# A change to a kernel

A Trainium2 kernel in raw Bass. Each change is traced through the code before it is run; then its result is given, and at the end why.

## The inputs

From the reference program:

~~~python
kernel_name = 'mk_xattn_seq_d2_seqx_r8_bd6df9'
~~~

The reference program's inputs, by name, type and shape:

~~~text
x: float32 [4, 256, 256]
ctx_2048: float32 [4, 512, 256]
L0_xattn_w_q: float32 [256, 256]
L0_xattn_w_k: float32 [256, 256]
L0_xattn_w_v: float32 [256, 256]
L0_xattn_w_o: float32 [256, 256]
L0_xattn_alpha: float32 []
L1_xattn_ln1_scale: float32 [256]
L1_xattn_ln1_offset: float32 [256]
L1_xattn_wq1: float32 [256, 2048]
L1_xattn_bq1: float32 [2048]
L1_xattn_wk1: float32 [256, 2048]
L1_xattn_bk1: float32 [2048]
L1_xattn_wv1: float32 [256, 2048]
L1_xattn_bv1: float32 [2048]
L1_xattn_wo1: float32 [2048, 256]
L1_xattn_bo1: float32 [256]
L1_xattn_bias_k1: float32 [1, 1, 16, 128]
L1_xattn_bias_v1: float32 [1, 1, 16, 128]
L1_xattn_ln2_scale: float32 [256]
L1_xattn_ln2_offset: float32 [256]
L1_xattn_wq2: float32 [256, 2048]
L1_xattn_bq2: float32 [2048]
L1_xattn_wk2: float32 [256, 2048]
L1_xattn_bk2: float32 [2048]
L1_xattn_wv2: float32 [256, 2048]
L1_xattn_bv2: float32 [2048]
L1_xattn_wo2: float32 [2048, 256]
L1_xattn_bo2: float32 [256]
L1_xattn_bias_k2: float32 [1, 1, 16, 128]
L1_xattn_bias_v2: float32 [1, 1, 16, 128]
L1_xattn_ln_mlp_scale: float32 [256]
L1_xattn_ln_mlp_offset: float32 [256]
L1_xattn_w_fc1: float32 [256, 1024]
L1_xattn_b_fc1: float32 [1024]
L1_xattn_w_fc2: float32 [1024, 256]
L1_xattn_b_fc2: float32 [256]
~~~

## The kernel

This version passes the check below. Parts that the changes do not touch are left out, as marked.

~~~python
from contextlib import ExitStack
import concourse.bass as bass
from concourse import mybir
F32 = mybir.dt.float32
F32R = mybir.dt.float32r
ALU = mybir.AluOpType
ACT = mybir.ActivationFunctionType
AX_X = mybir.AxisListType.X
P = 128
B, LQ, D = 4, 256, 256
T = 512
HEADS, DH = 16, 128
F = 1024
QT = LQ // P
DC = D // P
TC = T // P
FC = F // P
PAIRS = HEADS // 2
# ... lines 19 to 22 left out
SCALE = float(DH) ** -0.5
WK, WQ, WV, WO = range(4)
HI, LO = 0, 1
PASSES = ((HI, LO), (LO, HI), (HI, HI))
BQ, BK, BV, BIAS_K, BIAS_V, LN_G, LN_O, FC1_B = 0, 16, 32, 48, 64, 80, 82, 84
# ... lines 28 to 40 stand in the diff
    FILL = {name: n for n, name in enumerate(fill_order)}
    NF0 = len(fill_order)
    MLP_FILL = NF0 + 2 * 5 * B * PAIRS - 5
    MLP_ORDER = [1, 0, 2, 3]
    def unit(l, r, k):
# ... lines 46 to 54 stand in the diff
    LAST_AT = [LOOP_AT[l] + PER_PAIR[l] * (PAIRS - 1) for l in range(2)]
    def use0(what):
        return USES0.index(what)
    def use_last(l, what):
        return LAST_AT[l] + LAST[l].index(what)
    def use_out(l, r, b):
        if isinstance(r, int) and r == PAIRS - 1:
            return use_last(l, f"out{b}")
        return r * PER_PAIR[l] + (LOOP_AT[l] + (b + 1 if l == 0 and b else b))
    def use_ra(r):
        return use_last(0, "ra") if isinstance(r, int) else r * PER_PAIR[0] + (LOOP_AT[0] + 1)
    USES = LAST_AT[1] + len(LAST[1])
    with ExitStack() as ctx:
        def sb(name, shape, dt=F32):
            return ctx.enter_context(nc.sbuf_tensor(name, shape, dt))
        def ps(name, shape):
            return ctx.enter_context(nc.psum_tensor(name, shape, F32))
        def sem(name):
            return ctx.enter_context(nc.semaphore(name))
# ... lines 74 to 77 left out
        out_ps = ps("out_ps", [P, 512])
        down_ps = [[out_ps[:, 0:D], scores[:, 0, 0:D]], [mix_ps[:, 0:D], scores[:, 1, 0:D]]]
        cT = sb("cT", [P, 2, DC, B * T], F32R)
        hT = sb("hT", [P, 2, DC, B * LQ], F32R)
# ... lines 82 to 96 left out
        wbS = sb("wbS", [P, 2, 2, DC, HEADS], F32R)
# ... lines 98 to 111 left out
        h_full = sb("h_full", [P, DC, LQ])
# ... lines 113 to 115 left out
        ident = sb("ident", [P, P])
        ones = sb("ones", [P, P])
        b2_row = sb("b2_row", [P, D])
        bo_row = sb("bo_row", [P, 2, D])
# ... lines 120 to 125 stand in the diff
        r_full = sb("r_full", [P, D])
        wb_two = sb("wb_two", [P, DC, 2])
        p_pair = sb("p_pair", [P, B * QT, 2])
        act_bias = sb("act_bias", [P, 2, 2])
        nsb = sb("nsb", [P, B * QT, HEADS])
# ... lines 131 to 140 left out
        minus_half = sb("minus_half", [P, QT])
        rstd = sb("rstd", [P, QT])
        d_w0 = [sem(f"d_w0_{i}") for i in range(4)]
# ... lines 144 to 150 stand in the diff
        d_out = sem("d_out")
        fill_done, fill_hi, fill_lo = sem("fill_done"), sem("fill_hi"), sem("fill_lo")
        scores_done, max_ready, shift_ready, exp_done = sem("scores_done"), sem("max_ready"), sem("shift_ready"), sem("exp_done")
        act_bias_ready, eb_ready, zsum_ready, rz_ready, norm_done = sem("act_bias_ready"), sem("eb_ready"), sem("zsum_ready"), sem("rz_ready"), sem("norm_done")
        pt_done, pt_hi, pt_lo = sem("pt_done"), sem("pt_hi"), sem("pt_lo")
        mix_done, mix_hi, mix_lo = sem("mix_done"), sem("mix_hi"), sem("mix_lo")
        out_done, out_free = sem("out_done"), sem("out_free")
        w_ready = [sem(f"w_ready_{n}") for n in "kqvo"]
        split_hi = [sem(f"split_hi_{n}") for n in "kqvo"]
        w0_hi, w0_ready = sem("w0_hi"), sem("w0_ready")
        nat_hi, nat_ready = sem("nat_hi"), sem("nat_ready")
        consts_ready = sem("consts_ready")
        pool_chain, chain = sem("pool_chain"), sem("dve_chain")
        var_ready, rstd_ready, xn_ready, hT_ready = (sem(n) for n in ("var_ready", "rstd_ready", "xn_ready", "hT_ready"))
        nsb_ready, pb_ready, pbT_hi, pbT_ready = sem("nsb_ready"), sem("pb_ready"), sem("pbT_hi"), sem("pbT_ready")
        vec_ready, rt_ready, wb_used, wb_ready = sem("vec_ready"), sem("rt_ready"), sem("wb_used"), sem("wb_ready")
        wb_products, wb_pairs, r_ready = sem("wb_products"), sem("wb_pairs"), sem("r_ready")
        mlp_hi, mlp_ready = sem("mlp_hi"), sem("mlp_ready")
        down_done, result_ready = sem("down_done"), sem("result_ready")
# ... lines 170 to 180 left out
        def _(sp):
            ctx_dram = A["ctx_2048"].rearrange("b (c p) d -> b p c d", p=P)
            def load_w0(w):
                sp.dma_start(w_raw[:, w], w0_dram[w].rearrange("(c p) n -> p c n", p=P)).then_inc(d_w0[w], 16)
            def load_pair(l, w, r):
                sp.dma_start(w_raw[:, w], pair_dram(l, w, r)).then_inc(d_w[w], 16)
            sp.dma_start(nat_raw[:, 0], ctx_dram[0]).then_inc(d_nat[0], 16)
            load_w0(WQ)
            load_w0(WK)
            sp.dma_start(x[:], A["x"].rearrange("b (t p) d -> p (b t) d", p=P)).then_inc(d_x, 16)
# ... lines 191 to 197 stand in the diff
                for name, at in rows:
                    v = stage_dram(l, name)
                    if len(v.shape) == 4:
# ... lines 201 to 203 left out
                    sp.dma_start(vec_raw[at:at + HEADS, l, :], v).then_inc(d_vec, 16)
                for v, at in ((A[f"L1_xattn_ln{l+1}_scale"], LN_G), (A[f"L1_xattn_ln{l+1}_offset"], LN_O)):
                    sp.dma_start(vec_raw[at:at + DC, l, :], v.rearrange("(c k) -> c k", k=P)).then_inc(d_vec, 16)
            for v, at, n in ((A["L1_xattn_b_fc1"], FC1_B, FC), (A["L1_xattn_ln_mlp_scale"], FC1_B + FC, DC),
                             (A["L1_xattn_ln_mlp_offset"], FC1_B + FC + DC, DC)):
                sp.dma_start(vec_raw[at:at + n, 0, :], v.rearrange("(c k) -> c k", k=P)).then_inc(d_vec, 16)
            def ctx_batch(b):
                sp.wait_ge(fill_done, FILL[f"cT{b-2}1"] + 1)
                sp.wait_ge(nat_ready, b - 1)
                sp.dma_start(nat_raw[:, b % 2], ctx_dram[b]).then_inc(d_nat[b % 2], 16)
            ctx_batch(2)
            sp.wait_ge(w0_ready, 3)
# ... lines 216 to 220 left out
            def heads_of_wq(l, first, n):
                cols = bass.ds(first * DH, n * DH)
                sp.dma_start(ck_wq[:, :, 0:n * DH], wq_cols[l][:, :, cols]).then_inc(d_wq, 16)
                sp.dma_start(ck_bk[:, 0:n * DH], bk_cols[l][cols].partition_broadcast(P)).then_inc(d_bk, 16)
            def heads_of_wo(l, first, n):
                sp.dma_start(ck_wo[:, 0:n, :], wo_rows[l][:, bass.ds(first, n), :]).then_inc(d_wo, 16)
            heads_of_wq(0, 0, CHUNK_H)
            heads_of_wo(0, 0, CHUNK_H)
            sp.wait_ge(fill_done, FILL["WoT"] + 1)
            load_pair(0, WO, 0)
            ctx_batch(3)
            sp.dma_start(b2_row[:], A["L1_xattn_b_fc2"].partition_broadcast(P)).then_inc(d_small, 16)
            for l in range(2):
                sp.dma_start(bo_row[0:1, l, :], stage_dram(l, "bo").rearrange("(a n) -> a n", a=1)).then_inc(d_small, 16)
            for n in range(1, CHUNKS):
                sp.wait_ge(wb_used, n)
                heads_of_wq(0, n * CHUNK_H, CHUNK_H)
                sp.wait_ge(fill_done, FILL[f"RA{n-1}"] + 1)
                heads_of_wo(0, n * CHUNK_H, CHUNK_H)
            sp.wait_ge(wb_used, CHUNKS)
            heads_of_wq(1, 0, 2)
            sp.wait_ge(fill_done, FILL[f"RA{CHUNKS-1}"] + 1)
            heads_of_wo(1, 0, 2)
            def next_pair(l, r, ln, rn):
                for w in (WK, WQ, WV, WO):
                    sp.wait_ge(w_ready[w], r + (PAIRS * l + 1))
                    load_pair(ln, w, rn)
            with sp.Fori(0, PAIRS - 1) as r:
                next_pair(0, r, 0, r + 1)
                sp.wait_ge(wb_used, r + (CHUNKS + 1))
                heads_of_wq(1, r * 2 + 2, 2)
                sp.wait_ge(out_done, use_ra(r) + 1)
                heads_of_wo(1, r * 2 + 2, 2)
            next_pair(0, PAIRS - 1, 1, 0)
            sp.dma_start(w1_raw, A["L1_xattn_w_fc1"].rearrange("(c p) f -> p c f", p=P)).then_inc(d_mlp[0], 16)
            with sp.Fori(0, PAIRS - 1) as r:
                next_pair(1, r, 1, r + 1)
            for w in range(4):
                sp.wait_ge(w_ready[w], 2 * PAIRS)
            sp.dma_start(w2_raw, A["L1_xattn_w_fc2"].rearrange("(c p) n -> p c n", p=P)).then_inc(d_mlp[1], 16)
            out_dram = A["out"].rearrange("b (t p) d -> b p t d", p=P)
            for n, b in enumerate(MLP_ORDER):
                sp.wait_ge(result_ready, n + 1)
                sp.dma_start(out_dram[b], x[:, QT * b:QT * (b + 1), :]).then_inc(d_out, 16)
            sp.wait_ge(d_out, 16 * B)
        @block.gpsimd
        def _(pool):
# ... lines 268 to 277 left out
            nc.gpsimd.memset(ones[:], 1.0).then_inc(consts_ready, 1)
# ... lines 279 to 281 left out
            def split(hi, lo, raw, hi_sem, hi_count, done_sem):
                one = (ones[:, 0:1] if len(raw.shape) == 2 else ones[:, 0:1].rearrange("p (a b) -> p a b", a=1)).broadcast_to(raw.shape)
                nc.gpsimd.tensor_tensor(hi, raw, one, ALU.mult).then_inc(hi_sem, 1)
# ... lines 285 to 354 left out
        def _(act):
# ... lines 356 to 364 left out
            def pair_bias(l, r):
                both = vecT[:, l, 0:2 * HEADS].rearrange("p (w h) -> p w h", w=2)
                nc.scalar.activation(act_bias[:], both[:, :, bass.ds(r * 2, 2)], ACT.Copy).then_inc(act_bias_ready, 1)
            def startup_fill(name):
                f = FILL[name]
                pj = proj[f % 2]
                halves = pj[:].rearrange("p (a n) -> p a n", a=2)
                b = int(name[2]) if name[0] in "xc" else 0
                if name == "vec":
                    ins = hi_copy(f, vecT[:], pj[:, 0:2 * P].rearrange("p (a n) -> p a n", a=2))
                elif name == "M":
                    ins = hi_copy(f, mS[:, HI], halves)
                elif name[:2] == "xT":
                    ins = hi_copy(f, hT[:, HI, :, b * LQ:(b + 1) * LQ], halves)
                elif name[:2] == "cT":
                    ins = hi_copy(f, cT[:, HI, int(name[3]), b * T:(b + 1) * T], pj[:])
                elif name == "WoT":
                    ins = hi_copy(f, w0S[:, HI, WO], halves)
                elif name == "N":
                    ins = hi_copy(f, nS[:, HI], halves)
                elif name[0] == "G":
                    ins = hi_copy(f, gS[:, HI], halves)
                elif name[:2] == "RA":
# ... lines 388 to 393 stand in the diff
                    return step_fill_hi(f, {"K0": 0, "Q": 1, "K1": 2, "Va": 3, "Vb": 4}[name], 0, 0, 0, f % 2)
                ins.then_inc(fill_hi, 1)
            def step_fill_hi(f, kind, l, r, b, bank):
                pj = proj[bank]
                if kind in (0, 2):
                    h = kind // 2
                    ins = hi_biased(f, l, r, [(kT[:, HI, h], pj[:], (1, h))])
                elif kind == 1:
                    ins = hi_biased(f, l, r, [(qT[:, HI, h], pj[:, h * LQ:(h + 1) * LQ], (0, h)) for h in range(2)])
                else:
                    c = 2 * (kind - 3)
                    ins = hi_copy(f, vS[:, HI, b % 2, c:c + 2], pj[:].rearrange("p (c n) -> p c n", c=2))
                ins.then_inc(fill_hi, 1)
            def probsT_hi(u):
                for j in range(2):
                    act.wait_ge(pt_done, u * 2 + (j + 1))
                    nc.scalar.activation(probsT[:, HI, 2 * j:2 * j + 2], probsT_ps[:, 2 * j:2 * j + 2], ACT.Copy).then_inc(pt_hi, 1)
            def mix_hi_copy(u, dst, src):
                act.wait_ge(mix_done, u + 1)
                nc.scalar.activation(dst, src, ACT.Copy).then_inc(mix_hi, 1)
            def exps0(b):
                act.wait_ge(shift_ready, b + 1)
                for t in range(QT):
                    nc.scalar.activation(probs[:, t], scores[:, t], ACT.Exp, bias=shift[:, t:t + 1], scale=SCALE0,
                                         accum_out=z[:, t:t + 1]).then_inc(exp_done, 1)
# ... lines 419 to 431 left out
            def ln_full(n, use, l):
                act.wait_ge(out_done, use + 1)
                if n:
                    act.wait_ge(hT_ready, n)
# ... lines 436 to 440 left out
                ins.then_inc(out_free, 1)
            def mlp_gelu(n):
                f = n % FC
                act.wait_ge(fill_done, MLP_FILL + n + 1)
                if n >= 2:
                    act.wait_ge(fill_lo, MLP_FILL + n - 1)
                nc.scalar.activation(gelu_full[:, n % 2], proj[(MLP_FILL + n) % 2][:], ACT.Gelu,
                                     bias=vecT[:, 0, FC1_B + f:FC1_B + f + 1]).then_inc(fill_hi, 1)
            def ctx_hi(b):
                act.wait_ge(d_nat[b % 2], 16 * (b // 2 + 1))
                if b >= 2:
                    act.wait_ge(mix_done, b - 1)
                nc.scalar.activation(nat[:, b % 2, HI], nat_raw[:, b % 2], ACT.Copy).then_inc(nat_hi, 1)
            def w0_copy(w):
                act.wait_ge(d_w0[w], 16)
                nc.scalar.activation(w0S[:, HI, w], w_raw[:, w], ACT.Copy).then_inc(w0_hi, 1)
# ... lines 457 to 476 stand in the diff
                        pair_bias(0, 0)
# ... lines 478 to 484 stand in the diff
            startup_fill("RB0")
            def body(l, r, nxt):
                last = isinstance(r, int)
                for k in range(UNITS):
# ... lines 489 to 497 left out
                    def mix_out():
                        mix_hi_copy(u, mixT[:, HI, h], mix_ps[:, 0:LQ])
                        if last and h == 1:
                            act.wait_ge(out_done, use_last(l, f"pbT{b}") + 1)
                            nc.scalar.activation(pbT[:, HI], out_ps[:, 0:LQ], ACT.Copy).then_inc(pbT_hi, 1)
# ... lines 503 to 534 left out
        def _(dve):
# ... lines 536 to 548 left out
            def startup_fill(name):
                f = FILL[name]
                pj = proj[f % 2]
                halves = pj[:].rearrange("p (a n) -> p a n", a=2)
                b = int(name[2]) if name[0] in "xc" else 0
                if name == "vec":
                    dve.wait_ge(fill_hi, f + 1)
                    for l in range(2):
                        v = vecT[:, l]
                        nc.vector.tensor_copy(vt2[:, l, :, 0], v[:, BV:BV + HEADS])
                        nc.vector.tensor_tensor(vt2[:, l, :, 1], v[:, BIAS_V:BIAS_V + HEADS], v[:, BV:BV + HEADS], ALU.subtract)
                        ins = nc.vector.tensor_tensor(bqk[:, l], v[:, BQ:BQ + HEADS], v[:, BIAS_K:BIAS_K + HEADS], ALU.mult)
                elif name == "M":
                    ins = lo_sub(f, mS[:, LO], halves, mS[:, HI])
                elif name[:2] == "xT":
                    ins = lo_sub(f, hT[:, LO, :, b * LQ:(b + 1) * LQ], halves, hT[:, HI, :, b * LQ:(b + 1) * LQ])
                elif name[:2] == "cT":
                    c = int(name[3])
                    ins = lo_sub(f, cT[:, LO, c, b * T:(b + 1) * T], pj[:], cT[:, HI, c, b * T:(b + 1) * T])
                elif name == "WoT":
                    ins = lo_sub(f, w0S[:, LO, WO], halves, w0S[:, HI, WO])
                elif name == "N":
                    ins = lo_sub(f, nS[:, LO], halves, nS[:, HI])
                elif name[0] == "G":
                    ins = lo_sub(f, gS[:, LO], halves, gS[:, HI])
                elif name[:2] == "RA":
                    c = int(name[2])
                    dve.wait_ge(fill_hi, f + 1)
                    half = pj[:, 0:DC * CHUNK_H * 2].rearrange("p (c h v) -> p c h v", c=DC, v=2)[:, :, :, 1]
                    ins = nc.vector.tensor_copy(rt_raw[:, 0, 1, :, c * CHUNK_H:(c + 1) * CHUNK_H], half)
                elif name[:2] == "RB":
                    dve.wait_ge(fill_hi, f + 1)
                    ins = r_split(0)
                else:
                    return step_fill_lo(f, {"K0": 0, "Q": 1, "K1": 2, "Va": 3, "Vb": 4}[name], 0, 0, 0, f % 2)
                ins.then_inc(fill_lo, 1)
            def wb_chunk(c):
                dve.wait_ge(d_wq, 16 * (c + 1))
                dve.wait_ge(d_bk, 16 * (c + 1))
                for i in range(DC):
                    ins = nc.vector.tensor_tensor(ck_wq[:, i], ck_wq[:, i], ck_bk[:], ALU.mult)
                link(ins)
                nc.vector.reduce_sum(wb_full[:, 0, :, c * CHUNK_H:(c + 1) * CHUNK_H],
                                     ck_wq[:].rearrange("p c (h k) -> p c h k", k=DH), AX_X).then_inc(wb_used, 1)
                if c == CHUNKS - 1:
                    dve.wait_ge(wb_used, c + 1)
                    split(wbS[:, HI, 0], wbS[:, LO, 0], wb_full[:, 0]).then_inc(wb_ready, 1)
            def wb_pair(r):
                dve.wait_ge(d_wq, r * 16 + 16 * (CHUNKS + 1))
                dve.wait_ge(d_bk, r * 16 + 16 * (CHUNKS + 1))
                for i in range(DC):
                    ins = nc.vector.tensor_tensor(ck_wq[:, i, 0:PW], ck_wq[:, i, 0:PW], ck_bk[:, 0:PW], ALU.mult)
# ... lines 601 to 603 left out
                dve.wait_ge(wb_used, r + (CHUNKS + 1))
                nc.vector.tensor_tensor(wb_full[:, 1, :, bass.ds(r * 2, 2)], wb_two[:], wb_two[:], ALU.max).then_inc(wb_pairs, 1)
            def ra_pair(r):
                dve.wait_ge(out_done, use_ra(r) + 1)
                src = out_ps[:, 0:DC * 4].rearrange("p (c h v) -> p c h v", c=DC, v=2)
                for v in range(2):
                    ins = nc.vector.tensor_scalar(rt_raw[:, 1, v, :, bass.ds(r * 2, 2)], src[:, :, :, v], 1.0, None, ALU.mult)
                ins.then_inc(out_free, 1)
            def r_columns(l):
                dve.wait_ge(consts_ready, 5)
# ... lines 614 to 620 stand in the diff
                pj = proj[bank]
                if kind in (0, 2):
                    h = kind // 2
                    ins = lo_sub(f, kT[:, LO, h], pj[:], kT[:, HI, h], vecT[:, l, bass.ds(r * 2 + (BK + h), 1)])
                elif kind == 1:
                    for h in range(2):
                        ins = lo_sub(f, qT[:, LO, h], pj[:, h * LQ:(h + 1) * LQ], qT[:, HI, h], vecT[:, l, bass.ds(r * 2 + (BQ + h), 1)])
                else:
                    c = 2 * (kind - 3)
                    ins = lo_sub(f, vS[:, LO, b % 2, c:c + 2], pj[:].rearrange("p (c n) -> p c n", c=2), vS[:, HI, b % 2, c:c + 2])
                ins.then_inc(fill_lo, 1)
# ... lines 632 to 643 left out
            def shift0(b):
                maxima(b)
                nc.vector.tensor_scalar(shift[:], mx[:], -SCALE0, None, ALU.mult).then_inc(shift_ready, 1)
            def shifts(l, r, k):
                b, h = k // 2, k % 2
                maxima(unit(l, r, k))
                nc.vector.scalar_tensor_tensor(shift[:].rearrange("p (t a) -> p t a", a=1),
                                               mx[:].rearrange("p (t a) -> p t a", a=1), -SCALE,
                                               nsb[:, QT * b:QT * (b + 1), bass.ds(r * 2 + h, 1)],
                                               ALU.mult, ALU.min).then_inc(shift_ready, 1)
            def sums(l, r, k):
                u = unit(l, r, k)
                dve.wait_ge(eb_ready, u - B + 1)
                for t in range(QT):
                    if t:
                        dve.wait_ge(exp_done, u * 2 + 2)
                    nc.vector.tensor_tensor(zsum[:, t:t + 1], z[:, t:t + 1], eb[:, t:t + 1], ALU.add).then_inc(zsum_ready, 1)
# ... lines 661 to 666 left out
            def add_out(use, b):
                dve.wait_ge(out_done, use + 1)
                xb = x[:, QT * b:QT * (b + 1)]
                nc.vector.tensor_tensor(xb, out_ps[:].rearrange("p (t n) -> p t n", t=QT), xb, ALU.add).then_inc(out_free, 1)
            def ln_stats(use, b):
                dve.wait_ge(out_free, use + 1)
# ... lines 673 to 678 left out
                nc.vector.tensor_scalar(var[:], mv[:, :, 1], EPS, None, ALU.add).then_inc(var_ready, 1)
            def ln_x(n, b, mlp=False):
                dve.wait_ge(rstd_ready, n + 1)
                for t in range(QT):
                    ins = nc.vector.tensor_scalar(xn[:, t], x[:, QT * b + t], mv[:, t, 0:1], rstd[:, t:t + 1], ALU.subtract, ALU.mult)
                ins.then_inc(xn_ready, 1)
                if mlp:
                    for t in range(QT):
                        nc.vector.tensor_tensor(x[:, QT * b + t], x[:, QT * b + t], b2_row[:], ALU.add)
            def ln_split(use, b):
# ... lines 689 to 699 stand in the diff
            def w0_sub(n, w):
                dve.wait_ge(w0_hi, n + 1)
                nc.vector.tensor_tensor(w0S[:, LO, w], w_raw[:, w], w0S[:, HI, w].bitcast(F32), ALU.subtract).then_inc(w0_ready, 1)
            def sums0(b):
                dve.wait_ge(exp_done, 2 * b + 2)
                link(nc.vector.reciprocal(rz0[:, b], z[:]))
                link(nc.vector.tensor_scalar(rz0[:, b], rz0[:, b], alpha[:], None, ALU.mult))
            w0_sub(0, WQ)
            w0_sub(1, WK)
            for name in first_fills:
                startup_fill(name)
            shift0(0)
# ... lines 712 to 729 stand in the diff
                use = use0(f"delta{b}")
                dve.wait_ge(out_done, use + 1)
                for t in range(QT):
                    xt = x[:, QT * b + t]
# ... lines 734 to 752 stand in the diff
                    b, h = k // 2, k % 2
                    u = unit(l, r, k)
                    to = (l, r, b + 1) if b < B - 1 else (nxt + (0,) if nxt else None)
                    after = (l, r, k + 1) if k < UNITS - 1 else (nxt + (0,) if nxt else None)
                    if h == 0 and b:
                        add_out(use_out(l, r, b - 1), b - 1)
                        if last:
                            ln_stats(use_last(l, f"out{b - 1}"), b - 1)
# ... lines 761 to 770 left out
                    if h == 0:
                        fill(0)
                        sums(*after)
                        if l == 0 and k == 2:
                            wb_pair(r)
                            ra_pair(r)
# ... lines 777 to 788 stand in the diff
                            if b:
                                ln_split(use_last(l, f"lnT{b - 1}"), b - 1)
                            pair_weights(l, r, b, b + 1)
# ... lines 792 to 794 left out
                        mix_lo_sub(u, mixT[:, LO, h], mix_ps[:, 0:LQ], mixT[:, HI, h])
                        if last:
                            dve.wait_ge(pbT_hi, B * l + b + 1)
                            nc.vector.tensor_tensor(pbT[:, LO], out_ps[:, 0:LQ], pbT[:, HI].bitcast(F32), ALU.subtract).then_inc(out_free, 1)
# ... lines 799 to 802 left out
            for l in range(2):
                with dve.Fori(0, PAIRS - 1) as r:
                    body(l, r, (l, r + 1))
                body(l, PAIRS - 1, (1, 0) if l == 0 else None)
# ... lines 807 to 819 stand in the diff
                mlp_split(n)
            def result(n):
                b = MLP_ORDER[n]
                dve.wait_ge(down_done, n + 1)
                for t in range(QT):
                    xt = x[:, QT * b + t]
                    ins = nc.vector.tensor_tensor(xt, down_ps[b % 2][t], xt, ALU.add)
                ins.then_inc(result_ready, 1)
            ln_split(use_last(1, f"lnT{B - 1}"), B - 1)
# ... lines 829 to 836 left out
        def _(pe):
            def product(out, pairs):
                n = len(pairs) * len(PASSES)
                i = 0
                for a, b_ in pairs:
                    for s, t in PASSES:
                        ins = nc.tensor.matmul(out, a(s), b_(t), start=(i == 0), stop=(i == n - 1))
                        i += 1
                return ins
            def fill_bank(f):
                if isinstance(f, int) and f < 2:
                    return
                pe.wait_ge(fill_lo, f - 1)
            def startup_fill(name):
                f = FILL[name]
                pj = proj[f % 2]
# ... lines 853 to 873 left out
                elif name == "WoT":
                    pe.wait_ge(d_w0[WO], 16)
                    for v in range(DC):
                        for o in range(DC):
                            ins = nc.tensor.transpose(pj[:, (v * DC + o) * P:(v * DC + o + 1) * P], w_raw[:, WO, o, v * P:(v + 1) * P], ident[:])
                elif name == "N":
                    pe.wait_ge(w0_ready, 3)
                    pe.wait_ge(fill_lo, FILL["WoT"] + 1)
                    for i in range(DC):
                        ins = product(pj[:, i * D:(i + 1) * D],
                                      [(lambda s, v=v: w0S[:, s, WV, v, i * P:(i + 1) * P], lambda s, v=v: w0S[:, s, WO, v]) for v in range(DC)])
                elif name[0] == "G":
                    b = int(name[1])
                    pe.wait_ge(fill_lo, max(FILL["M"], FILL[f"xT{b}"]) + 1)
                    for j in range(DC):
                        ins = product(pj[:, j * LQ:(j + 1) * LQ],
                                      [(lambda s, i=i: mS[:, s, i, j * P:(j + 1) * P], lambda s, i=i: hT[:, s, i, b * LQ:(b + 1) * LQ]) for i in range(DC)])
                elif name[:2] == "RA":
                    ck, l = int(name[2]), 0
                    pe.wait_ge(d_wo, 16 * (ck + 1))
                    for c in range(DC):
# ... lines 895 to 905 stand in the diff
                pj = proj[bank]
                if wait:
                    fill_bank(f)
# ... lines 909 to 912 left out
                if kind in (0, 2):
                    h = kind // 2
                    ins = product(pj[:], [(lambda s, c=c: wS[:, s, WK, c, h * DH:(h + 1) * DH], lambda s, c=c: cT[:, s, c, b * T:(b + 1) * T]) for c in range(DC)])
                elif kind == 1:
                    for h in range(2):
                        ins = product(pj[:, h * LQ:(h + 1) * LQ],
                                      [(lambda s, c=c: wS[:, s, WQ, c, h * DH:(h + 1) * DH], lambda s, c=c: hT[:, s, c, b * LQ:(b + 1) * LQ]) for c in range(DC)])
# ... lines 920 to 925 left out
            def unit_scores(l, r, k, ready):
                h = k % 2
                u = unit(l, r, k)
                pe.wait_ge(fill_lo, ready + 1)
# ... lines 930 to 941 left out
            def mix(l, r, k, ready):
# ... lines 943 to 945 left out
                if ready is not None:
                    pe.wait_ge(fill_lo, ready + 1)
# ... lines 948 to 956 left out
            def step_out(l, r, b):
                last = isinstance(r, int)
# ... lines 959 to 961 left out
                use = use_out(l, r, b)
                pe.wait_ge(out_free, use)
                for t in range(QT):
                    terms = [(lambda s, h=h: mixT[:, s, h, t * P:(t + 1) * P], lambda s, h=h: wS[:, s, WO, h]) for h in range(2)]
                    if last:
                        if l:
                            pe.wait_ge(r_ready, 1)
                        terms.append((lambda s: pbT[:, s, t * P:(t + 1) * P], lambda s: rS[:, s, l]))
                    ins = product(out_ps[:, t * D:(t + 1) * D], terms)
                ins.then_inc(out_done, 1)
            def ln_transposes(n, use):
                pe.wait_ge(xn_ready, n + 1)
                pe.wait_ge(out_free, use)
                for c in range(DC):
                    for t in range(QT):
                        ins = nc.tensor.transpose(out_ps[:, (c * QT + t) * P:(c * QT + t + 1) * P], xn[:, t, c * P:(c + 1) * P], ident[:])
                ins.then_inc(out_done, 1)
            def bias_logits(n, use, l, b):
# ... lines 980 to 996 stand in the diff
                    ins = product(scores[:, t], [(lambda s, j=j: gS[:, s, j, t * P:(t + 1) * P], lambda s, j=j: cT[:, s, j, b * T:(b + 1) * T])
                                                 for j in range(DC)])
                ins.then_inc(scores_done, 1)
            pe.wait_ge(consts_ready, 5)
            for name in first_fills:
                startup_fill(name)
            scores0(0)
            for name in second_fills:
                startup_fill(name)
            for b in range(B):
# ... lines 1007 to 1010 left out
                for name in slot_fills[b]:
# ... lines 1012 to 1016 left out
                for i in range(DC):
                    ins = product(mix_ps[:, i * LQ:(i + 1) * LQ],
                                  [(lambda s, c=c: nat[:, b % 2, s, c, i * P:(i + 1) * P], lambda s, c=c: probsT[:, s, c]) for c in range(TC)])
                ins.then_inc(mix_done, 1)
                if b:
                    ln_transposes(b - 1, use0(f"lnT{b-1}"))
                pe.wait_ge(mix_lo, b + 1)
                pe.wait_ge(fill_lo, FILL["N"] + 1)
                if b:
                    pe.wait_ge(out_free, use0(f"delta{b}"))
                for t in range(QT):
# ... lines 1028 to 1043 stand in the diff
                for c in range(DC):
                    for h in range(2):
                        at = (c * 2 + h) * 2
                        v = vt2[:, 1, bass.ds(r * 2 + h, 1), :].rearrange("p a v -> p (a v)")
                        ins = nc.tensor.matmul(out_ps[:, at:at + 2], ck_wo[:, h, c * P:(c + 1) * P], v, start=True, stop=True)
                ins.then_inc(out_done, 1)
            def up(n):
# ... lines 1051 to 1057 left out
                if f == 0:
                    pe.wait_ge(hT_ready, 8 + 2 * half + 2)
# ... lines 1060 to 1068 left out
            def body(l, r, nxt):
                last = isinstance(r, int)
                for k in range(UNITS):
# ... lines 1072 to 1086 left out
                    if h == 0:
                        fill(0)
                        if l == 0 and k == 2:
# ... lines 1090 to 1097 stand in the diff
                    else:
                        fill(3)
                        mix(l, r, k, None)
                        if last:
                            pe.wait_ge(out_free, use_last(l, f"pbT{b}"))
                            pe.wait_ge(pb_ready, (PAIRS - 1 + B) * l + PAIRS + b)
                            for t in range(QT):
                                ins = nc.tensor.transpose(out_ps[:, t * P:(t + 1) * P], p_bias[:, QT * b + t], ident[:])
                            ins.then_inc(out_done, 1)
                        fill(4)
                        step_out(l, r, b)
            for l in range(2):
                with pe.Fori(0, PAIRS - 1) as r:
                    body(l, r, (l, r + 1))
                body(l, PAIRS - 1, (1, 0) if l == 0 else None)
                n = 4 * (l + 1) + B - 1
                if l == 1:
# ... lines 1115 to 1129 stand in the diff
                if i == 0:
                    pe.wait_ge(out_free, USES)
                for f in range(FC):
                    if i == 1:
                        pe.wait_ge(fill_lo, MLP_FILL + f + 1)
# ... lines 1135 to 1137 left out
            for f in range(FC + 2):
                if f < FC:
                    up(FC + f)
                if f >= 2:
                    pe.wait_ge(fill_lo, MLP_FILL + FC + f - 1)
# ... lines 1143 to 1170 left out
~~~

## The check

Each version is built for the chip and then run in the instruction-level simulator with its race detector on. The run must end, and the outputs must be finite and agree with the reference within bounds. A version can fail by a data race, a semaphore race, a deadlock, NaN or inf, wrong values, a read of memory that it has not written, or a refusal by the build. The simulator fills memory that was never written with NaN and refuses most reads of bytes that still belong to an earlier tile.

## Change 1, to the kernel above

~~~diff
--- before.py
+++ after.py
@@ -28,13 +28,13 @@
 CHUNK_H = 4
 CHUNKS = HEADS // CHUNK_H
 def startup_fills():
-    first = ["xT0", "cT00", "cT01", "M", "G0"]
-    second = ["xT1", "cT10", "cT11", "G1"]
-    slots = []
-    for b in range(B):
-        ahead = [f"xT{b+2}", f"cT{b+2}0", f"cT{b+2}1", f"G{b+2}"] if b < B - 2 else []
-        slots.append((["vec", "WoT", "N"] if b == 0 else []) + ahead + [[], ["K0", "K1"], ["Va", "Vb", "RA0"], ["RA1", "RA2"]][b])
-    tail = ["Q", "RA3", "RB0"]
+    first = ["xT0", "cT00", "M", "cT01", "xT1", "G0", "cT10"]
+    second = ["G1", "cT11", "WoT"]
+    slots = [["xT2", "cT20", "cT21", "N", "G2", "vec"],
+             ["xT3", "cT30", "cT31", "G3", "K0", "K1", "RA0"],
+             ["Va", "Vb", "RA1", "Q"],
+             ["RA2"]]
+    tail = ["RA3", "RB0"]
     return first, second, slots, tail, first + second + sum(slots, []) + tail
 def xattn_kernel(nc, A):
     first_fills, second_fills, slot_fills, tail_fills, fill_order = startup_fills()
@@ -46,9 +46,10 @@
         return r * UNITS + (B + UNITS * PAIRS * l + k)
     def step_fill(l, r, b, f):
         return r * (5 * B) + (NF0 + 5 * B * PAIRS * l + 5 * b + f - 5)
-    USES0 = ["delta0", "lnT0", "delta1", "lnT1", "delta2", "lnT2", "delta3", "sb0", "sb1", "sb2", "lnT3", "sb3"]
-    LAST = [["pbT0", "out0", "ra", "lnT0", "pbT1", "out1", "sb0", "lnT1", "pbT2", "out2", "sb1", "lnT2",
-             "pbT3", "out3", "sb2", "lnT3", "sb3", "rb"],
+    USES0 = ["delta0", "lnT0", "delta1", "lnT1", "delta2", "lnT2", "delta3",
+             "sbT0", "sb0", "sbT1", "sb1", "lnT3", "sbT2", "sb2", "sbT3", "sb3"]
+    LAST = [["pbT0", "out0", "ra", "lnT0", "pbT1", "out1", "sbT0", "sb0", "lnT1",
+             "pbT2", "out2", "sbT1", "sb1", "lnT2", "pbT3", "out3", "sbT2", "rb", "sb2", "lnT3", "sbT3", "sb3"],
             ["pbT0", "out0", "lnT0", "pbT1", "out1", "lnT1", "pbT2", "out2", "lnT2", "pbT3", "out3", "lnT3"]]
     PER_PAIR = [B + 1, B]
     LOOP_AT = [len(USES0), len(USES0) + PER_PAIR[0] * (PAIRS - 1) + len(LAST[0])]
@@ -120,6 +121,8 @@
         alpha = sb("alpha", [P, 1])
         vt2 = sb("vt2", [P, 2, HEADS, 2])
         bqk = sb("bqk", [P, 2, HEADS])
+        bqk_sum = sb("bqk_sum", [HEADS, 2])
+        logits = sb("logits", [HEADS, LQ])
         wb_full = sb("wb_full", [P, 2, DC, HEADS])
         rt_raw = sb("rt_raw", [P, 2, 2, DC, HEADS])
         rt = sb("rt", [P, DC, P])
@@ -144,7 +147,7 @@
         d_nat = [sem(f"d_nat{i}") for i in range(2)]
         d_x = sem("d_x")
         d_vec = sem("d_vec")
-        d_small = sem("d_small")
+        d_small, d_alpha = sem("d_small"), sem("d_alpha")
         d_mlp = [sem(f"d_mlp_fc{i}") for i in (1, 2)]
         d_wq, d_wo, d_bk = sem("d_ck_wq"), sem("d_ck_wo"), sem("d_ck_bk")
         d_w = [sem(f"d_w_{n}") for n in "kqvo"]
@@ -191,7 +194,7 @@
             sp.dma_start(nat_raw[:, 1], ctx_dram[1]).then_inc(d_nat[1], 16)
             load_w0(WV)
             load_w0(WO)
-            sp.dma_start(alpha[:], A["L0_xattn_alpha"].partition_broadcast(P)).then_inc(d_small, 16)
+            sp.dma_start(alpha[:], A["L0_xattn_alpha"].partition_broadcast(P)).then_inc(d_alpha, 16)
             sp.wait_ge(consts_ready, 5)
             rows = [("bq", BQ), ("bk", BK), ("bv", BV), ("bias_k", BIAS_K), ("bias_v", BIAS_V)]
             for l in range(2):
@@ -388,6 +391,8 @@
                     c = int(name[2])
                     half = pj[:, 0:DC * CHUNK_H * 2].rearrange("p (c h v) -> p c h v", c=DC, v=2)[:, :, :, 0]
                     ins = hi_copy(f, rt_raw[:, 0, 0, :, c * CHUNK_H:(c + 1) * CHUNK_H], half)
+                    if c == 0:
+                        ins = nc.scalar.activation(bqk_sum[:], pj[0:HEADS, 32:34], ACT.Copy)
                 elif name[:2] == "RB":
                     ins = hi_copy(f, r_full[:], pj[:, 0:D])
                 else:
@@ -457,20 +462,18 @@
             ctx_hi(0)
             w0_copy(WQ)
             w0_copy(WK)
-            for name in first_fills:
+            for name in first_fills + second_fills[:1]:
                 startup_fill(name)
-            for name in second_fills:
+            exps0(0)
+            for name in second_fills[1:]:
                 startup_fill(name)
             w0_copy(WV)
-            exps0(0)
             ctx_hi(1)
             for b in range(B):
                 probsT_hi(b)
-                if b < B - 1:
-                    exps0(b + 1)
-                if b in (1, 2):
-                    ctx_hi(b + 1)
-                for name in slot_fills[b]:
+                for n, name in enumerate(slot_fills[b]):
+                    if n == 2 and b < B - 1:
+                        exps0(b + 1)
                     startup_fill(name)
                     if name == "vec":
                         act.wait_ge(fill_hi, FILL["vec"] + 1)
@@ -478,7 +481,8 @@
                 mix_hi_copy(b, mixT[:, HI], mix_ps[:].rearrange("p (c q) -> p c q", c=DC))
                 if b:
                     ln_full(b - 1, use0(f"lnT{b-1}"), 0)
-            startup_fill("Q")
+                if b in (1, 2):
+                    ctx_hi(b + 1)
             exps(0, 0, 0)
             startup_fill("RA3")
             ln_full(B - 1, use0(f"lnT{B-1}"), 0)
@@ -614,7 +618,7 @@
                 nc.vector.reduce_sum(rt[:, :, 0:1], rt_raw[:, l, 0], AX_X)
                 nc.vector.tensor_copy(rt[:, :, 1:1 + HEADS], rt_raw[:, l, 1]).then_inc(rt_ready, 1)
             def r_split(l):
-                dve.wait_ge(d_small, 64)
+                dve.wait_ge(d_small, 48)
                 link(nc.vector.tensor_tensor(r_full[0:1, :], r_full[0:1, :], bo_row[0:1, l, :], ALU.add))
                 return split(rS[:, HI, l], rS[:, LO, l], r_full[:])
             def step_fill_lo(f, kind, l, r, b, bank):
@@ -689,11 +693,12 @@
                 dve.wait_ge(out_free, use + 1)
                 hi, lo = (hT[:, s, :, b * LQ:(b + 1) * LQ] for s in (HI, LO))
                 split(hi, lo, h_full[:]).then_inc(hT_ready, 1)
-            def bias_logits(use, b):
+            def bias_logits(use, l):
                 dve.wait_ge(out_done, use + 1)
-                nc.vector.tensor_scalar(nsb[:, QT * b:QT * (b + 1)],
-                                        out_ps[:, 0:QT * HEADS].rearrange("p (t h) -> p t h", t=QT),
-                                        -SCALE, None, ALU.mult).then_inc(out_free, 1)
+                nc.vector.tensor_scalar(logits[:], out_ps[0:HEADS, 0:LQ], bqk_sum[:, l:l + 1], -SCALE, ALU.add, ALU.mult).then_inc(out_free, 1)
+            def logits_rows(use, b):
+                dve.wait_ge(out_done, use + 1)
+                nc.vector.tensor_copy(nsb[:, QT * b:QT * (b + 1)], out_ps[:, 0:QT * HEADS].rearrange("p (t h) -> p t h", t=QT)).then_inc(out_free, 1)
             def mlp_split(n):
                 dve.wait_ge(fill_hi, MLP_FILL + n + 1)
                 split(gelu[HI][n % FC], gelu[LO][n % FC], gelu_full[:, n % 2]).then_inc(fill_lo, 1)
@@ -712,18 +717,22 @@
             for name in second_fills:
                 startup_fill(name)
             w0_sub(2, WV)
-            dve.wait_ge(d_small, 16)
+            dve.wait_ge(d_alpha, 16)
             sums0(0)
             for b in range(B):
                 if b < B - 1:
                     shift0(b + 1)
                 probsT_lo(b)
-                if b < B - 1:
-                    sums0(b + 1)
-                for name in slot_fills[b]:
+                if b:
+                    ln_x(b - 1, b - 1)
+                if b == B - 1:
+                    wb_chunk(CHUNKS - 2)
+                for n, name in enumerate(slot_fills[b]):
+                    if n == 2 and b < B - 1:
+                        sums0(b + 1)
                     startup_fill(name)
                 if b:
-                    wb_chunk(b - 1)
+                    wb_chunk(b - 1 if b < B - 1 else CHUNKS - 1)
                 mix_lo_sub(b, mixT[:, LO], mix_ps[:].rearrange("p (c q) -> p c q", c=DC), mixT[:, HI])
                 if b:
                     ln_split(use0(f"lnT{b-1}"), b - 1)
@@ -734,19 +743,22 @@
                     ins = nc.vector.scalar_tensor_tensor(xt, out_ps[:, t * D:(t + 1) * D], rz0[:, b, t:t + 1], xt, ALU.mult, ALU.add)
                 ins.then_inc(out_free, 1)
                 ln_stats(use, b)
-                ln_x(b, b)
-            startup_fill("Q")
-            wb_chunk(CHUNKS - 1)
-            bias_logits(use0("sb0"), 0)
+            bias_logits(use0("sbT0"), 0)
+            logits_rows(use0("sb0"), 0)
+            ln_x(B - 1, B - 1)
             shifts(0, 0, 0)
+            bias_logits(use0("sbT1"), 0)
+            startup_fill("RA3")
+            dve.wait_ge(fill_lo, FILL["RA3"] + 1)
+            r_columns(0)
+            logits_rows(use0("sb1"), 1)
             sums(0, 0, 0)
-            startup_fill("RA3")
-            bias_logits(use0("sb1"), 1)
-            bias_logits(use0("sb2"), 2)
             ln_split(use0(f"lnT{B-1}"), B - 1)
-            r_columns(0)
+            bias_logits(use0("sbT2"), 0)
             startup_fill("RB0")
-            bias_logits(use0("sb3"), 3)
+            logits_rows(use0("sb2"), 2)
+            bias_logits(use0("sbT3"), 0)
+            logits_rows(use0("sb3"), 3)
             def body(l, r, nxt):
                 last = isinstance(r, int)
                 for k in range(UNITS):
@@ -777,12 +789,16 @@
                             if last:
                                 dve.wait_ge(wb_pairs, PAIRS)
                                 split(wbS[:, HI, 1], wbS[:, LO, 1], wb_full[:, 1]).then_inc(wb_ready, 1)
+                                dve.wait_ge(out_free, use_ra(r) + 1)
+                                r_columns(1)
                         if last and b:
                             ln_x(4 * (l + 1) + b - 1, b - 1, mlp=l == 1)
                         fill(1)
                         if last and l == 0 and b >= 2:
-                            bias_logits(use_last(l, f"sb{b - 2}"), b - 2)
+                            bias_logits(use_last(l, f"sbT{b - 2}"), 1)
                         mix_lo_sub(u, mixT[:, LO, h], mix_ps[:, 0:LQ], mixT[:, HI, h])
+                        if last and l == 0 and b >= 2:
+                            logits_rows(use_last(l, f"sb{b - 2}"), b - 2)
                         fill(2)
                     else:
                         if last:
@@ -807,13 +823,14 @@
                 ln_stats(use_last(l, f"out{B - 1}"), B - 1)
                 ln_x(4 * (l + 1) + B - 1, B - 1, mlp=l == 1)
                 if l == 0:
-                    bias_logits(use_last(l, f"sb{B - 2}"), B - 2)
-                    ln_split(use_last(l, f"lnT{B - 1}"), B - 1)
-                    bias_logits(use_last(l, f"sb{B - 1}"), B - 1)
-                    r_columns(1)
+                    bias_logits(use_last(l, f"sbT{B - 2}"), 1)
                     use = use_last(0, "rb")
                     dve.wait_ge(out_done, use + 1)
                     nc.vector.tensor_copy(r_full[:], out_ps[:, 0:D]).then_inc(out_free, 1)
+                    logits_rows(use_last(l, f"sb{B - 2}"), B - 2)
+                    ln_split(use_last(l, f"lnT{B - 1}"), B - 1)
+                    bias_logits(use_last(l, f"sbT{B - 1}"), 1)
+                    logits_rows(use_last(l, f"sb{B - 1}"), B - 1)
                     dve.wait_ge(out_free, use + 1)
                     r_split(1).then_inc(r_ready, 1)
             for n in range(5, FC):
@@ -895,11 +912,16 @@
                         for h in range(CHUNK_H):
                             at = (c * CHUNK_H + h) * 2
                             ins = nc.tensor.matmul(pj[:, at:at + 2], ck_wo[:, h, c * P:(c + 1) * P], vt2[:, l, ck * CHUNK_H + h, :], start=True, stop=True)
+                    if ck == 0:
+                        for l in range(2):
+                            ins = nc.tensor.matmul(pj[0:HEADS, 32 + l:33 + l], bqk[:, l], ones[:, 0:1], start=True, stop=True)
                 elif name[:2] == "RB":
                     pe.wait_ge(rt_ready, 1)
                     for c in range(DC):
                         ins = nc.tensor.transpose(pj[:, c * P:(c + 1) * P], rt[:, c], ident[:])
                 else:
+                    if name == "Q":
+                        pe.wait_ge(hT_ready, 1)
                     return step_fill_mm(f, {"K0": 0, "Q": 1, "K1": 2, "Va": 3, "Vb": 4}[name], 0, 0, 0, f % 2, wait=False)
                 ins.then_inc(fill_done, 1)
             def step_fill_mm(f, kind, l, r, b, bank, wait=True):
@@ -980,17 +1002,16 @@
                 pe.wait_ge(hT_ready, n + 1)
                 pe.wait_ge(out_free, use)
                 pe.wait_ge(wb_ready, l + 1)
-                for t in range(QT):
-                    out = out_ps[:, t * HEADS:(t + 1) * HEADS]
-                    i = 0
-                    for c in range(DC):
-                        for s, s2 in PASSES:
-                            nc.tensor.matmul(out, hT[:, s, c, b * LQ + t * P:b * LQ + (t + 1) * P], wbS[:, s2, l, c], start=(i == 0), stop=False)
-                            i += 1
-                    ins = nc.tensor.matmul(out, ones[:], bqk[:, l], start=False, stop=True)
+                ins = product(out_ps[0:HEADS, 0:LQ],
+                              [(lambda s, c=c: wbS[:, s, l, c], lambda s, c=c: hT[:, s, c, b * LQ:(b + 1) * LQ]) for c in range(DC)])
+                ins.then_inc(out_done, 1)
+            def logits_transposes(use):
+                pe.wait_ge(out_free, use)
+                for t in range(QT):
+                    ins = nc.tensor.transpose(out_ps[:, t * HEADS:(t + 1) * HEADS], logits[:, t * P:(t + 1) * P], ident[0:HEADS, 0:HEADS])
                 ins.then_inc(out_done, 1)
             def scores0(b):
-                pe.wait_ge(fill_lo, FILL[f"G{b}"] + 1)
+                pe.wait_ge(fill_lo, max(FILL[f"G{b}"], FILL[f"cT{b}1"]) + 1)
                 if b:
                     pe.wait_ge(exp_done, 2 * b)
                 for t in range(QT):
@@ -1028,16 +1049,18 @@
                     ins = product(out_ps[:, t * D:(t + 1) * D],
                                   [(lambda s, i=i: mixT[:, s, i, t * P:(t + 1) * P], lambda s, i=i: nS[:, s, i]) for i in range(DC)])
                 ins.then_inc(out_done, 1)
-            pe.wait_ge(hT_ready, 1)
-            startup_fill("Q")
-            bias_logits(0, use0("sb0"), 0, 0)
+            bias_logits(0, use0("sbT0"), 0, 0)
             unit_scores(0, 0, 0, FILL["Q"])
+            logits_transposes(use0("sb0"))
+            bias_logits(1, use0("sbT1"), 0, 1)
             startup_fill("RA3")
-            bias_logits(1, use0("sb1"), 0, 1)
-            bias_logits(2, use0("sb2"), 0, 2)
+            logits_transposes(use0("sb1"))
             ln_transposes(B - 1, use0(f"lnT{B-1}"))
+            bias_logits(2, use0("sbT2"), 0, 2)
             startup_fill("RB0")
-            bias_logits(3, use0("sb3"), 0, 3)
+            logits_transposes(use0("sb2"))
+            bias_logits(3, use0("sbT3"), 0, 3)
+            logits_transposes(use0("sb3"))
             def ra_pair(r):
                 pe.wait_ge(out_free, use_ra(r))
                 pe.wait_ge(d_wo, r * 16 + 16 * (CHUNKS + 1))
@@ -1090,8 +1113,10 @@
                             ra_pair(r)
                         fill(1)
                         if last and l == 0 and b >= 2:
-                            bias_logits(4 * (l + 1) + b - 2, use_last(l, f"sb{b - 2}"), 1, b - 2)
+                            bias_logits(4 * (l + 1) + b - 2, use_last(l, f"sbT{b - 2}"), 1, b - 2)
                         mix(l, r, k, step_fill(l, r, b, 4))
+                        if last and l == 0 and b >= 2:
+                            logits_transposes(use_last(l, f"sb{b - 2}"))
                         fill(2)
                         if last and b:
                             ln_transposes(4 * (l + 1) + b - 1, use_last(l, f"lnT{b - 1}"))
@@ -1115,15 +1140,17 @@
                     for f in range(5, FC):
                         up(f)
                 if l == 0:
-                    bias_logits(n - 1, use_last(l, f"sb{B - 2}"), 1, B - 2)
-                ln_transposes(n, use_last(l, f"lnT{B - 1}"))
-                if l == 0:
-                    bias_logits(n, use_last(l, f"sb{B - 1}"), 1, B - 1)
+                    bias_logits(n - 1, use_last(l, f"sbT{B - 2}"), 1, B - 2)
                     pe.wait_ge(rt_ready, 2)
                     pe.wait_ge(out_free, use_last(0, "rb"))
                     for c in range(DC):
                         ins = nc.tensor.transpose(out_ps[:, c * P:(c + 1) * P], rt[:, c], ident[:])
                     ins.then_inc(out_done, 1)
+                    logits_transposes(use_last(l, f"sb{B - 2}"))
+                ln_transposes(n, use_last(l, f"lnT{B - 1}"))
+                if l == 0:
+                    bias_logits(n, use_last(l, f"sbT{B - 1}"), 1, B - 1)
+                    logits_transposes(use_last(l, f"sb{B - 1}"))
             pe.wait_ge(mlp_ready, 8)
             pe.wait_ge(mix_lo, B + 2 * UNITS * PAIRS)
             for i in (1, 0):
~~~

### Trace

1. Hunks in order.
- `startup_fills`: fill order, slots, tail; changes many `FILL` indices and `proj[f % 2]` banks.
- `USES0`/`LAST[0]`: 16 and 22 uses of `out_ps`, with new `sbT*` uses and `rb` earlier.
- New SBUF `bqk_sum` [16,2] and `logits` [16,256]; new semaphore `d_alpha`; the alpha DMA moves to it.
- ACT: RA0 also copies `pj[0:HEADS, 32:34]`; `exps0`, `ctx_hi` and Q move.
- DVE: `r_split` waits 48; `bias_logits` becomes two stages; `ln_x`, `sums0`, `wb_chunk`, `r_columns` move.
- PE: `bqk` sums in RA0, transposed logits product, `logits_transposes`, `scores0` wait, tail order.

2. Fill list by hand: xT0 0, cT00 1, M 2, cT01 3, xT1 4, G0 5, cT10 6, G1 7, cT11 8, WoT 9, xT2 10, cT20 11, cT21 12, N 13, G2 14, vec 15, xT3 16, cT30 17, cT31 18, G3 19, K0 20, K1 21, RA0 22, Va 23, Vb 24, RA1 25, Q 26, RA2 27, RA3 28, RB0 29. `NF0` is 30. The old list also held 30 names, none dropped.
- Do fixed offsets still cover the producers? `step_fill(0,0,0,f)` gives 25+f, so f=4 waits for `fill_lo` 30, past Vb, and f=2 for 28, past K0, K1 and Q. The first score takes `FILL["Q"]`, so `fill_lo` 27. Covered.

3. Does every engine visit fills in that order? PE, ACT and DVE all run first, second, slots, RA3, RB0. ACT takes G1 before `exps0(0)`. PE runs `scores0(0)` before G1, and DVE runs `shift0(0)` before G1's low part, so `shift_ready` 1 depends on nothing after G1. DVE's `sums0(0)` waits for `exp_done` 2 after WoT, by which time ACT has issued `exps0(0)`. No cycle.

4. `scores0(b)` wait: b=0 is max(5,3)+1 = 6; b=1 is max(7,8)+1 = 9; b=3 is max(19,18)+1 = 20. G waits for M and its xT. The late cT11 is covered by the new max.

5. Is `z` or `shift` overwritten too soon? `exps0(b+1)` waits `shift_ready` b+2. DVE issues that `shift0(b+1)` after `sums0(b)`, itself gated by `exp_done` 2b+2. `probs` is safe because `probsT_hi(b)` precedes and waits both `pt_done` counts. Slots 0, 1 and 2 have 6, 7 and 4 names, so `n == 2` occurs in each; slot 3 needs none.

6. Loader cycles. `ctx_batch(3)` needs cT11 and `nat_ready` 2; ACT issues `ctx_hi(1)` before the batch loop. `w0_ready` 3 comes before the loop on DVE. RA1 needs the second `ck_wo`: SP needs `wb_used` 1 (DVE, end of b=1) and RA0. At b=3, `wb_chunk(2)` waits `d_wq` 48; SP sends it after `wb_used` 2, from the end of b=2. RA2 needs RA1 only. `wb_chunk(3)` waits 64, sent after `wb_used` 3 and RA1. These close.

7. `ctx_hi(2)` now comes at the end of ACT's b=1, after K0 and K1. Could Pool hold K0's weights behind the third context split? Pool's order (285 to 354) is left out. If that split stood before `w_ready` for K, a cycle would exist; no printed line shows it. For PE, `ctx_hi(2)` precedes the mix of b=2, and its own `mix_done` 1 wait is met at b=0. This stays a residual risk.

8. `out_ps` uses. PE startup: delta0, lnT0, delta1, lnT1, delta2, lnT2, delta3, sbT0, sb0, sbT1, sb1, lnT3, sbT2, sb2, sbT3, sb3, equal to `USES0`. Last pair of layer 0: k=1 pbT0, out0; k=2 ra, lnT0; k=3 pbT1, out1; k=4 sbT0, sb0, lnT1; k=5 pbT2, out2; k=6 sbT1, sb1, lnT2; k=7 pbT3, out3; then sbT2, rb, sb2, lnT3, sbT3, sb3. It equals `LAST[0]`. DVE's consumers have matching order, and each PE writer waits `out_free` equal to its use, which also keeps two engines off the bank.

9. `logits` data: DVE writes it with `.then_inc(out_free, 1)` at sbT; PE's `pe.wait_ge(out_free, use)` for sb is beyond that use, so the write precedes the transpose. The next write comes after `logits_rows`, which waited `out_done` for that sb. With rb between sbT2 and sb2 the same counts hold. The transpose takes [16,128] with a [16,16] identity and fills [128,16] twice; `logits_rows` reads exactly those 32 columns.

10. `bqk_sum`: is it written before use and correct? DVE writes `bqk` in vec (15); RA0 (22) needs `fill_lo` 21 through `fill_bank`. PE computes `bqk[:, l]` transposed times a ones column into [16,1], a sum over partitions, as the old ones matmul did. Columns 32 and 33 are clear of RA's 16. Each group is a single matmul, so the Trainium skill's PSUM warning about `first_mm` clearing another open group's bits does not bite. ACT's second copy carries `fill_hi`; the skill calls ScalarE's queue strict FIFO, and the DVE waits on that increment in RA0. Then `(x + bqk_sum) * -SCALE` equals the old formula. The scalar is a [16,1] SBUF column on the same start partition as the PSUM input: legal.

11. `d_small` now receives b2_row plus two bo_row loads: 48, as waited. Alpha has its own 16. No shared early count.

12. `ln_x(b-1)` now runs in batch b. Does `ln_stats(b)` spoil `mv` first? It stands at the batch's end, after it. `xn` was last read by lnT(b-2), whose release DVE met in `ln_split(b-2)`. PE needs `xn_ready` b only after the mix; DVE signals it before the slot fills. Q waits `hT_ready` 1, produced at the end of DVE's b=1; PE meets Q in b=2. Closed.

13. `r_columns(0)` follows a wait on RA3's own `fill_lo`; ACT's half is behind `fill_hi`. `r_columns(1)` at k=2 follows `ra_pair` and a wait for its `out_free`, so all sixteen columns exist. Does it overwrite `rt` still read by RB0? DVE's RB0 waited `fill_hi` 30, after those transposes. PE's `rt_ready` 2 is met long before rb. `r_split(1)` waits for rb's release.

14. Last pair, k=4: PE's sbT0 needs `hT_ready` 5, given by `ln_split` in k=3, and `wb_ready` 2, given at k=2. DVE takes sbT0, then the mix subtraction, then sb0; PE issues sbT0, mix, sb0. No cycle. Layer 1's `nsb` rows for batch 0 are rewritten only after batch 0 of the last pair has used them, as far as the printed readers show.

15. Weighing: no printed line gives a fault. The riskiest new access is PE's read of `logits`, closed by `pe.wait_ge(out_free, use)` after the DVE increment. The only open matter is Pool's unseen order against the later `ctx_hi(2)`, a possible deadlock. The forecast is a pass.

Verdict before the run: it passes the check (chance of passing: 77 in 100).

### Result

The version passed the check.

## Why change 1 passed

A near version failed with a semaphore race:

~~~text
SemaphoreRace: SP (I-93) increments semaphore 108:d_small from 16 to 32 and is not ordered after DVE (I-2036)'s wait for it >= 16, which can be met by SP (I-59) (incremented it to 16) and also by this update: on hardware the wait may pass after either.
~~~

From that version to this one:

~~~diff
--- before.py
+++ after.py
@@ -148,5 +148,5 @@
         d_x = sem("d_x")
         d_vec = sem("d_vec")
-        d_small = sem("d_small")
+        d_small, d_alpha = sem("d_small"), sem("d_alpha")
         d_mlp = [sem(f"d_mlp_fc{i}") for i in (1, 2)]
         d_wq, d_wo, d_bk = sem("d_ck_wq"), sem("d_ck_wo"), sem("d_ck_bk")
@@ -195,5 +195,5 @@
             load_w0(WV)
             load_w0(WO)
-            sp.dma_start(alpha[:], A["L0_xattn_alpha"].partition_broadcast(P)).then_inc(d_small, 16)
+            sp.dma_start(alpha[:], A["L0_xattn_alpha"].partition_broadcast(P)).then_inc(d_alpha, 16)
             sp.wait_ge(consts_ready, 5)
             rows = [("bq", BQ), ("bk", BK), ("bv", BV), ("bias_k", BIAS_K), ("bias_v", BIAS_V)]
@@ -619,5 +619,5 @@
                 nc.vector.tensor_copy(rt[:, :, 1:1 + HEADS], rt_raw[:, l, 1]).then_inc(rt_ready, 1)
             def r_split(l):
-                dve.wait_ge(d_small, 64)
+                dve.wait_ge(d_small, 48)
                 link(nc.vector.tensor_tensor(r_full[0:1, :], r_full[0:1, :], bo_row[0:1, l, :], ALU.add))
                 return split(rS[:, HI, l], rS[:, LO, l], r_full[:])
@@ -718,5 +718,5 @@
                 startup_fill(name)
             w0_sub(2, WV)
-            dve.wait_ge(d_small, 16)
+            dve.wait_ge(d_alpha, 16)
             sums0(0)
             for b in range(B):
@@ -750,4 +750,5 @@
             bias_logits(use0("sbT1"), 0)
             startup_fill("RA3")
+            dve.wait_ge(fill_lo, FILL["RA3"] + 1)
             r_columns(0)
             logits_rows(use0("sb1"), 1)
~~~

The riskiest place is the count that releases DVE into `sums0(0)`, which reads `alpha`. In the near version the alpha load raises `d_small` and DVE waits for 16 on it. SP later adds three more loads to the same semaphore, `b2_row` and two `bo_row` rows.

The message says SP (I-93) takes `d_small` from 16 to 32 without being ordered after DVE (I-2036)'s wait for 16. I-59 is the alpha load and I-93 likely the `b2_row` load. SP reaches that load after `sp.wait_ge(fill_done, FILL["WoT"] + 1)` and the two waits of `ctx_batch(3)`, for cT11 (fill 8) and for `nat_ready` 2, whose producer is not printed. WoT is now fill 9, in `second`, and DVE runs that whole list before its wait. Of DVE's signals PE's WoT needs only `fill_lo` 8 there, so it says nothing about that wait. In the kernel before the change WoT stood in slot 0; which line ordered the later increment there, after the wait or after the alpha load's increment, is not printed.

The passing version gives alpha its own `d_alpha`, so `dve.wait_ge(d_alpha, 16)` has one producer. `d_small` then counts three loads, and `dve.wait_ge(d_small, 48)` is its full total. The passing version also adds `dve.wait_ge(fill_lo, FILL["RA3"] + 1)` before `r_columns(0)`; that line does not touch `d_small`, and the message does not speak of it.

The rule is in the message: a wait must not be meetable by an unordered later increment. The Trainium skill's DMA page gives the hardware reason: engines finish independently, so two DMAs in flight sharing a semaphore can fill each other's count. No chip run is shown.

The trace in hindsight. The forecast was right. Step 11 decided it: 48 for three loads, 16 on alpha's own semaphore, "No shared early count". It is terse and does not say why a count shared with alpha would be dangerous here.

Step 6 is false in "RA2 needs RA1 only": RA2 waits `d_wo` 48, and SP sends that chunk after `sp.wait_ge(wb_used, n)` with n = 2 as well as after RA1; `fill_bank` also asks `fill_lo` 26. `wb_used` 2 comes at the end of DVE's batch 2, before RA2, so the conclusion stands.

Step 7 rested on left-out Pool lines; the pass settles its doubt for the simulator. Step 14's `nsb` readers were also partly unprinted.

To carry over. When a change reorders work around a DMA semaphore that several loads share, check for each wait below the final total that every later increment is ordered after that wait or after the increments that it counts; otherwise an early-needed load wants its own semaphore.
